# A change to a kernel

A Trainium2 kernel in raw Bass. Each change is traced through the code before it is run; then its result is given, and at the end why.

## The inputs

From the reference program:

~~~python
kernel_name = 'mk_decoder_preln_d2_seqx_r8_e7a213'
~~~

The reference program's inputs, by name, type and shape:

~~~text
x: float32 [2, 512, 128]
ctx_1024: float32 [2, 77, 128]
mask_BxSxS2_bk1: bool [2, 512, 77]
mask_Bx1x1xS2_if1: int32 [2, 1, 1, 77]
L0_attn_W_in: float32 [384, 128]
L0_attn_W_out: float32 [128, 128]
L0_attn_W_g1: float32 [128, 128]
L0_attn_W_g2: float32 [128, 128]
L0_attn_ln_w: float32 [128]
L0_xattn_Wq: float32 [128, 128]
L0_xattn_bq: float32 [128]
L0_xattn_Wk: float32 [128, 128]
L0_xattn_bk: float32 [128]
L0_xattn_Wv: float32 [128, 128]
L0_xattn_bv: float32 [128]
L0_xattn_Wo: float32 [128, 128]
L0_xattn_bo: float32 [128]
L0_ffn_Wr: float32 [128, 8]
L0_ffn_br: float32 [8]
L0_ffn_W1: float32 [8, 128, 256]
L0_ffn_W3: float32 [8, 128, 256]
L0_ffn_W2: float32 [8, 256, 128]
L1_attn_Wq: float32 [128, 128]
L1_attn_bq: float32 [128]
L1_attn_Wk: float32 [128, 128]
L1_attn_bk: float32 [128]
L1_attn_Wv: float32 [128, 128]
L1_attn_bv: float32 [128]
L1_xattn_Wq: float32 [128, 128]
L1_xattn_bq: float32 [128]
L1_xattn_Wk: float32 [128, 128]
L1_xattn_bk: float32 [128]
L1_xattn_Wv: float32 [128, 128]
L1_xattn_bv: float32 [128]
L1_xattn_Wo: float32 [128, 128]
L1_xattn_bo: float32 [128]
L1_ffn_Wr: float32 [128, 8]
L1_ffn_W1: float32 [8, 128, 512]
L1_ffn_b1: float32 [8, 512]
L1_ffn_W2: float32 [8, 512, 128]
L1_ffn_b2: float32 [8, 128]
~~~

## The kernel

This version passes the check below. Parts that the changes do not touch are left out, as marked.

~~~python
from collections import namedtuple
from contextlib import ExitStack
import numpy as np
import concourse.bass as bass
from concourse import mybir
ALU = mybir.AluOpType
ACT = mybir.ActivationFunctionType
AX = mybir.AxisListType
F32 = mybir.dt.float32
F32R = mybir.dt.float32r
BF16 = mybir.dt.bfloat16
U32 = mybir.dt.uint32
I32 = mybir.dt.int32
U8 = mybir.dt.uint8
B, S, D = 2, 512, 128
P = 128
TPB = S // P
NT = B * TPB
KEYS, H, HD = 77, 16, 8
HK = H * KEYS
NCH = -(-HK // P)
LASTR = HK - (NCH - 1) * P
NHC = 3
# ... lines 24 to 27 left out
CAP = int(S / E1 * 1.25)
LEVELS = 8
EPS = 1e-5
BIG = 1024.0
HEADS_OF_BANK = (5, 5, 6)
HEAD_BASE = (0, 5, 10)
PK = KEYS + 1
GH = 5
GROUPS = [(g * GH * HD, min(GH * HD, D - g * GH * HD)) for g in range(-(-H // GH))]
GROUP_COLS = [3 * n + P for _, n in GROUPS]
Q_WINDOWS, K_WINDOWS = (2, 0), (1, 3)
STACK_BANKS = {(0, 0): (3, 4, 6, 1), (0, 1): (5, 3, 4, 6), (1, 0): (3, 2, 1, 0), (1, 1): (5, 3, 4, 6)}
BY_DVE = (1, 3)
HLO = [min(P * c // KEYS, H - NHC) for c in range(NCH)]
XSCALE = float(HD) ** -0.5
ASCALE = float(D) ** -0.5
LN_X, LN_GLA, LN_X0, LN_F0, LN_ATT, LN_X1, LN_F1 = range(7)
LN_AT = {kb: n for n, kb in enumerate([
    (LN_X, 0), (LN_X, 1), (LN_GLA, 0), (LN_GLA, 1), (LN_X0, 0), (LN_X0, 1), (LN_F0, 0), (LN_F0, 1),
    (LN_ATT, 0), (LN_X1, 0), (LN_ATT, 1), (LN_X1, 1), (LN_F1, 0), (LN_F1, 1)])}
def norm_before(k, b):
    return max([n + 1 for (_, bb), n in LN_AT.items() if bb == b and n < LN_AT[k, b]], default=0)
LN_BEFORE = [[LN_AT[LN_X0, 1] + 1 + (i > 6) for i in range(NT + 2)],
             [LN_AT[LN_ATT, 1] + 1 + (i > 2) + (i > 6) for i in range(NT + 2)]]
UNITS = [(b, e) for b in range(B) for e in range(E0)]
LEVEL_BANK = ((5, 6), (7, 4))
VREP_BANK = (3, 1)
A_TILES = ((0,), (1, 3), (2,))
A_COLS = (S, S, 2 * P)
A_PLACE = {0: (0, 0), 1: (1, 0), 3: (1, 3 * P), 2: (2, 0)}
A_BANK = ((5, 5, 5, 5, 5, 5, 5), (5, 3, 4, 5, 6, 3, 5))
def columns(*parts):
    at, out = 0, {}
    for name, n in parts:
        out[name] = (at, n)
        at += n
    return out, at
EARLY, EARLY_N = columns(("win", 3 * D), ("wg1", D), ("wg2", D), ("wout", D), ("lnw", 1), ("ident", P))
GLA_MASK_N = LEVELS * P
WORK, WORK_N = columns(
# ... lines 68 to 75 left out
HALF, HALF_N = columns(("ident", P), ("below", P), ("ones", P), ("future", P), ("maskout", H * PK))
COPIES = 3
FILL_GLA = (10, 3, 4, 3, 4)
FILL_ROUTING = (8, 8, 4, 4)
WX = 1
def program(nc, x, early, glamask, work, half, padmask, keymask, keyrows, selection, ffn0, ffn1, out):
    ctx = ExitStack()
    with ctx:
        def sb(name, shape, dt=F32):
            return ctx.enter_context(nc.sbuf_tensor(name, shape, dt))
        X = sb("X", [P, NT, D])
        N = sb("N", [P, NT, D])
# ... lines 88 to 96 left out
        def wk(name, lo=0, n=None):
            at, size = WORK[name]
            return work_sb[:, at + lo:at + (size if n is None else lo + n)]
        def ea(name, lo=0, n=None):
            at, size = EARLY[name]
            return early_sb[:, at + lo:at + (size if n is None else lo + n)]
        def hf(name, rows=P):
            at, size = HALF[name]
            return half_sb[0:rows, at:at + size].bitcast(BF16)
        def arena(name, cols):
            offset = -(-nc.sbuf_base // 32) * 32
            return sb(name, [P, cols]), offset
# ... lines 109 to 177 left out
        bank = [ctx.enter_context(nc.psum_tensor(f"bank{i}", [P, 512], F32)) for i in range(8)]
# ... lines 179 to 184 left out
        k_hi k_lo k_pick k_stack q_mm q_hi q_lo q_pick q_stack_act q_stack_dve score score_free rmax probs_ready exp_ready pT pT_ready pv heads_r rsum_r hT hT_ready
        wo x_bias x_res
        r_mm logit top topi topf diff ediff one w1 w2 eq1 coef_p coef
        w_hi w_lo x_hi x_lo gu act hid down x_ffn act_free
# ... lines 189 to 191 left out
        s = namedtuple("Signals", names)(*[ctx.enter_context(nc.semaphore(n)) for n in names])
# ... lines 193 to 196 left out
        def total(level, b):
            if level == 0:
                return seq(decay, b)
            at = sum(NT * P >> i for i in range(1, level))
            n = S >> level
            return totals[:, at + b * n:at + (b + 1) * n]
        def window(g, w):
            f0, n = GROUPS[g]
            at = sum(GROUP_COLS[:g]) + w * n
            return pick[:, at:at + P]
# ... lines 207 to 226 left out
        def _(pool):
# ... lines 228 to 250 left out
            def values(l, b):
                pool.wait_ge(s.vr_kept, b + 1)
                m = wk("rowmask") if l == 0 else rowm1[:, b, :]
                m = m.rearrange("p (n one) -> p n one", one=1)
                pv = vrep_sb[:, b, :].rearrange("p (c l n) -> p c l n", c=NCH, l=2)[:, :, l, :]
                pool.tensor_tensor(
                    vblk[:, l, b, :, 0:HD].rearrange("p (c h) f -> p c h f", c=NCH),
                    pv.rearrange("p c (h f) -> p c h f", h=NHC),
                    m.broadcast_to([P, NCH * NHC, HD]).rearrange("p (c h) f -> p c h f", c=NCH), ALU.mult)
                pool.tensor_copy(vblk[:, l, b, :, HD:HD + 1], m).then_inc(s.vb_ready, 1)
# ... lines 261 to 279 left out
            def add_bias(l, b):
                pool.wait_ge(s.normed, LN_AT[LN_X1 if l else LN_X0, b] + 1)
                xs = X[:, b * TPB:(b + 1) * TPB, :]
                bo = wk("bo1" if l else "bo0").rearrange("p (one d) -> p one d", one=1).broadcast_to([P, TPB, D])
                pool.tensor_tensor(xs, xs, bo, ALU.add).then_inc(s.x_bias, 1)
            def attention(b):
                pool.wait_ge(s.a_max, b + 1)
                pool.partition_all_reduce(gmax[:, b:b + 1], amax[:, b, 3:4], P, bass.bass_isa.ReduceOp.max).then_inc(s.a_gmax, 1)
                pool.wait_ge(s.a_sum, b + 1)
                pool.partition_all_reduce(gsum[:, b:b + 1], asum[:, b, 3:4], P, bass.bass_isa.ReduceOp.add).then_inc(s.a_gsum, 1)
            def ones_row(b):
                pool.tensor_scalar(
                    qstack[b][:, :, :].rearrange("p g (j t) -> p (g j) t", j=TPB),
                    ident.rearrange("p (one t) -> p one t", one=1).broadcast_to([P, len(GROUPS) * TPB, P]),
                    0.0, 1.0, ALU.mult, ALU.add).then_inc(s.ones_row, 1)
# ... lines 295 to 303 left out
            for b in range(B):
                pool.wait_ge(s.x_hi, b + 1)
                pool.wait_ge(s.nT, LN_AT[LN_F0, b] + 1)
                pool.tensor_tensor(xlo[:, b, :], seq(nT, b), xhi[:, b, :], ALU.subtract).then_inc(s.x_lo, 1)
            attention(0)
# ... lines 309 to 326 left out
        def _(act):
            def ln_rstd(k, b):
                i = LN_AT[k, b]
                moments, logvar, rstd = moments2[:, i % 2], logvar2[:, i % 2], rstd2[:, i % 2]
                act.wait_ge(s.moments, i + 1)
                if i >= 2:
                    act.wait_ge(s.normed, i - 1)
                act.activation(logvar[:, :], moments[:, :, 1], ACT.Ln, bias=tiny[:, 0:1]).then_inc(s.logvar, 1)
                act.wait_ge(s.logvar, i + 1)
                act.activation(rstd[:, :], logvar[:, :], ACT.Exp, scale=-0.5).then_inc(s.rstd, 1)
            def ln_out(k, b, scale=1.0):
                act.wait_ge(s.turned, LN_AT[k, b] + 1)
                if k == LN_F0:
                    act.copy(xhi[:, b, :], bank[7][:, :]).then_inc(s.x_hi, 1)
                act.activation(seq(nT, b), bank[7][:, :], ACT.Copy, scale=scale).then_inc(s.nT, 1)
            act.wait_ge(s.setup, 1)
            act.preload_act_table_set("natural_log_exp_and_others")
            for b in range(B):
                ln_rstd(LN_X, b)
                ln_out(LN_X, b)
            for b in range(B):
# ... lines 348 to 366 left out
            for g, (f0, n) in enumerate(GROUPS):
                act.wait_ge(s.k_pick, g + 1)
                act.copy(kstack[0:3 * n, g, :], bank[2 * (g % 2)][0:3 * n, 0:nk]).then_inc(s.k_stack, 1)
            act.preload_act_table_set("natural_log_exp_and_others")
            for b in range(B):
                act.wait_ge(s.khat_T, b + 1)
                act.copy(seq(khat, b)[:, 0:3 * P], bank[2 * b][:, 0:3 * P]).then_inc(s.khat_ready, 1)
            for b in range(B):
                ln_rstd(LN_GLA, b)
                ln_out(LN_GLA, b, scale=ea("lnw"))
            def norm_hi(b):
                act.wait_ge(s.normed, LN_AT[LN_F1, b] + 1)
                act.copy(xhi[:, b, :], N[:, b * TPB:(b + 1) * TPB, :].rearrange("p j d -> p (j d)")).then_inc(s.n_hi, 1)
            def query(l, b):
                act.wait_ge(s.q_mm, 2 * l + b + 1)
                if 2 * l + b:
                    act.wait_ge(s.q_pick, len(GROUPS) * (2 * l + b))
                act.activation(qhi[:, :], bank[5][:, :], ACT.Identity, bias=wk(f"bq{l}")).then_inc(s.q_hi, 1)
            def stack(l, b, g):
                n = GROUPS[g][1]
                act.wait_ge(s.q_pick, len(GROUPS) * (2 * l + b) + g + 1)
                if l:
                    act.wait_ge(s.ones_row, b + 1)
                act.copy(qstack[b][0:3 * n, g, :], bank[STACK_BANKS[l, b][g]][0:3 * n, :]).then_inc(s.q_stack_act, 1)
            def attention(b, part):
                if part == 0:
                    act.wait_ge(s.a_qk, 2 * b + 1)
                    act.activation(seq(aqT, b), bank[A_BANK[b][0]][:, :], ACT.Identity, bias=wk("abq")).then_inc(s.a_q, 1)
                elif part == 1:
                    act.wait_ge(s.a_qk, 2 * b + 2)
                    act.activation(seq(akT, b), bank[A_BANK[b][1]][:, :], ACT.Identity, bias=wk("abk")).then_inc(s.a_k, 1)
                elif part < 5:
                    k = part - 2
                    act.wait_ge(s.a_score, 3 * b + k + 1)
                    act.copy(expo[:, b, k, 0:A_COLS[k]], bank[A_BANK[b][3 + k]][:, 0:A_COLS[k]]).then_inc(s.a_raw, 1)
                else:
                    act.wait_ge(s.a_gmax, b + 1)
                    act.mul(nmax[:, b:b + 1], gmax[:, b:b + 1], -ASCALE).then_inc(s.a_nmax, 1)
                    act.wait_ge(s.a_nmax, b + 1)
                    for k, n in enumerate(A_COLS):
                        act.activation(expo[:, b, k, 0:n], expo[:, b, k, 0:n], ACT.Exp, bias=nmax[:, b:b + 1],
                                       scale=ASCALE, accum_out=asum[:, b, k:k + 1]).then_inc(s.a_exp, 1)
            def router_exp(b):
                cf = coef[:, b * TPB:(b + 1) * TPB, :]
                act.wait_ge(s.b_shift, b + 1)
                act.activation(cf, cf, ACT.Exp).then_inc(s.b_exp, 1)
            def cross(l):
                for i in range(NT + 2):
                    if i == TPB:
                        stack(l, 1, 0)
                        stack(l, 1, 2)
                    if l == 0:
                        if i == 2:
                            ln_out(LN_X0, 1)
                        if i == 7:
                            ln_out(LN_F0, 0)
                    else:
                        if i == 0:
                            ln_out(LN_ATT, 1)
                            attention(1, 0)
                            attention(1, 1)
                        if i == 3:
                            ln_out(LN_X1, 1)
                        if i == 7:
                            ln_out(LN_F1, 0)
                        if i == 8:
                            norm_hi(0)
                    for k in range(3):
                        if k == 2 and i >= 2:
                            g = l * NT + i - 2
                            act.wait_ge(s.hT, g + 1)
                            act.activation(headsT[:, :], bank[7][:, 0:P], ACT.Identity, bias=wk(f"bv{l}")).then_inc(s.hT_ready, 1)
                        if 1 <= i <= NT:
                            g = l * NT + i - 1
                            if g and k == 0:
                                act.wait_ge(s.pv, g)
                            act.wait_ge(s.pT, 3 * g + k + 1)
                            pt = bank[3 + (3 * g + k) % 2]
                            if k < 2:
                                act.copy(ptT[:, 4 * k:4 * k + 4, :].rearrange("p c q -> p (c q)"), pt[:, :]).then_inc(s.pT_ready, 1)
                            else:
                                act.copy(ptT[:, 8, :], pt[:, 0:P])
                                act.copy(ptT[0:LASTR, 9, :], pt[0:LASTR, P:2 * P]).then_inc(s.pT_ready, 1)
                    if i == TPB - 1:
                        query(l, 1)
                    if (l, i) == (1, 1):
                        attention(1, 5)
                    if i < NT:
                        g = l * NT + i
                        act.wait_ge(s.probs_ready, 3 * g + 3)
                        act.activation(probs[:, g % 2, :], probs[:, g % 2, :], ACT.Exp, scale=XSCALE).then_inc(s.exp_ready, 1)
                    if l == 0:
                        if i == 0:
                            ln_rstd(LN_X0, 1)
                        if i == 5:
                            ln_rstd(LN_F0, 0)
                    if l == 1:
                        if i == 5:
                            ln_rstd(LN_F1, 0)
                        if i == 0:
                            for part in range(2, 5):
                                attention(1, part)
                        if i == 2:
                            ln_rstd(LN_X1, 1)
                        if i == 8:
                            router_exp(0)
            ln_rstd(LN_X0, 0)
            ln_out(LN_X0, 0)
            query(0, 0)
            stack(0, 0, 0)
            stack(0, 0, 2)
            cross(0)
            act.wait_ge(s.diff, 1)
            act.activation(two[:, 1, 0:TPB], two[:, 0, 0:TPB], ACT.Exp).then_inc(s.ediff, 1)
            for i in range(len(UNITS)):
                for u in range(C0 * i, C0 * i + C0):
                    act.wait_ge(s.gu, u + 1)
                    if u >= 2:
                        act.wait_ge(s.hid, u - 1)
                    act.activation(gact[:, u % 2, :], bank[2 * (u % 2)][:, :], ACT.Silu).then_inc(s.act, 1)
                    if (i, u % C0) == (E0 + 2, 0):
                        attention(0, 0)
                    if (i, u % C0) == (E0 + 2, 1):
                        attention(0, 1)
                    if (i, u % C0) == (E0 + 3, 0):
                        attention(0, 2)
                    if (i, u % C0) == (E0 + 3, 1):
                        attention(0, 3)
                    if (i, u % C0) == (E0 + 4, 0):
                        attention(0, 4)
                    if (i, u % C0) == (E0 + 6, 1):
                        ln_out(LN_X1, 0)
                    if (i, u % C0) == (E0 + 7, 1):
                        query(1, 0)
                if i == 0:
                    act.preload_act_table_set("natural_log_exp_and_others")
                    ln_rstd(LN_F0, 1)
                if i == 1:
                    ln_out(LN_F0, 1)
                if i == 2:
                    act.preload_act_table_set("natural_log_exp_and_others")
                    act.wait_ge(s.diff, 2)
                    act.activation(two[:, 1, TPB:NT], two[:, 0, TPB:NT], ACT.Exp).then_inc(s.ediff, 1)
                if i == E0:
                    act.preload_act_table_set("natural_log_exp_and_others")
                    ln_rstd(LN_ATT, 0)
                if i == E0 + 1:
                    ln_out(LN_ATT, 0)
                if i == E0 + 4:
                    act.preload_act_table_set("natural_log_exp_and_others")
                    attention(0, 5)
                if i == E0 + 5:
                    act.preload_act_table_set("natural_log_exp_and_others")
                    ln_rstd(LN_X1, 0)
            stack(1, 0, 0)
            stack(1, 0, 2)
            act.preload_act_table_set("natural_log_exp_and_others")
            ln_rstd(LN_ATT, 1)
            cross(1)
            def dispatched(b):
                for hf_ in range(2):
                    act.wait_ge(s.xd, 2 * b + hf_ + 1)
                    act.copy(xd[:, 4 * hf_:4 * hf_ + 4, b, :],
                             bank[hf_][:, 0:4 * CAP].rearrange("p (e c) -> p e c", e=4)).then_inc(s.xd_ready, 1)
            ln_rstd(LN_F1, 1)
            norm_hi(1)
            ln_out(LN_F1, 1)
            router_exp(1)
            dispatched(0)
            dispatched(1)
            for n in range(E1 * B):
                e, b = n // B, n % B
                act.wait_ge(s.dpT, n + 1)
                act.copy(dpT[:, b, e, :], bank[b][0:CAP, :]).then_inc(s.dpT_ready, 1)
        @block.vector
        def _(dve):
            def ln_moments(k, b, src):
                i = LN_AT[k, b]
                stats, moments = stats2[:, i % 2], moments2[:, i % 2]
                if i >= 2:
                    dve.wait_ge(s.normed, i - 1)
                for j in range(TPB):
                    last = dve.bn_stats(stats[:, j, :], src[:, b * TPB + j, :])
                last.then_inc(s.stats, 1)
                dve.wait_ge(s.stats, i + 1)
                for j in range(TPB):
                    last = dve.bn_aggr(moments[:, j, :], stats[:, j, :])
                last.then_inc(s.moments, 1)
            def ln_norm(k, b, src):
                i = LN_AT[k, b]
                moments, rstd = moments2[:, i % 2], rstd2[:, i % 2]
                dve.wait_ge(s.rstd, i + 1)
                if norm_before(k, b):
                    dve.wait_ge(s.turned, norm_before(k, b))
                for j in range(TPB):
                    last = dve.tensor_scalar(N[:, b * TPB + j, :], src[:, b * TPB + j, :], moments[:, j, 0:1],
                                             rstd[:, j:j + 1], ALU.subtract, ALU.mult)
                last.then_inc(s.normed, 1)
            def ln(k, b, src):
                ln_moments(k, b, src)
                ln_norm(k, b, src)
            dve.memset(tiny[:, :], EPS).then_inc(s.setup, 1)
            dve.wait_ge(s.x_in0, 16)
            ln(LN_X, 0, X)
            dve.wait_ge(s.x_in1, 16)
            ln(LN_X, 1, X)
            for b in range(B):
                dve.wait_ge(s.sigq, b + 1)
                dve.tensor_tensor(seq(qp, b), bank[0][:, :], seq(sig, b), ALU.mult).then_inc(s.q_ready, 1)
            dve.wait_ge(s.glam_in, 16)
            dve.wait_ge(s.A_zero, 1)
            for lv in range(LEVELS):
                for b in range(B):
                    i = B * lv + b
                    dve.wait_ge(s.level_mm, i + 1)
                    if lv == 0:
                        dve.wait_ge(s.f_ready, b + 1)
                        dve.tensor_tensor(seq(qp, b), seq(qp, b), seq(decay, b), ALU.mult).then_inc(s.qp_step, 1)
                    else:
                        seg = 1 << (lv - 1)
                        if lv >= 2:
                            dve.wait_ge(s.tot_step, B * (lv - 2) + b + 1)
                        dve.wait_ge(s.qp_step, i - B + 1)
                        qv = seq(qp, b).rearrange("p (n two g) -> p n two g", two=2, g=seg)[:, :, 1, :]
                        left = total(lv - 1, b).rearrange("p (n two) -> p n two", two=2)[:, :, 0]
                        left = left.rearrange("p (n one) -> p n one", one=1).broadcast_to([P, S // (2 * seg), seg])
                        dve.tensor_tensor(qv, qv, left, ALU.mult).then_inc(s.qp_step, 1)
                    if lv:
                        dve.wait_ge(s.level_kept, i - B + 1)
                    dve.copy_predicated(
                        seq(A, b).rearrange("p (j t) -> p j t", j=TPB),
                        tile(glam, lv).rearrange("p (one t) -> p one t", one=1).broadcast_to([P, TPB, P]).bitcast(U32),
                        bank[LEVEL_BANK[lv % 2][b]][:, :].rearrange("p (j t) -> p j t", j=TPB)).then_inc(s.level_kept, 1)
                if lv == 1:
                    dve.wait_ge(s.k_hi, 1)
                    for l in range(2):
                        cols = slice(l * B * PK, (l + 1) * B * PK)
                        last = dve.scalar_tensor_tensor(out=qlo[:, cols], in0=bank[2][:, cols], scalar=wk(f"bk{l}"), in1=qhi[:, cols],
                                                        op0=ALU.add, op1=ALU.subtract)
                    last.then_inc(s.k_lo, 1)
            for c in range(3):
                for b in range(B):
                    dve.wait_ge(s.upd, 3 * (b + 1))
                    u = bank[2 * b][:, c * P:(c + 1) * P]
                    if c == 0:
                        dve.tensor_copy(state[:, b, 0, :], u).then_inc(s.state_ready, 1)
                    else:
# ... lines 614 to 632 left out
            def query_rest(l, b):
                dve.wait_ge(s.q_hi, 2 * l + b + 1)
                dve.scalar_tensor_tensor(out=qlo[:, :], in0=bank[5][:, :], scalar=wk(f"bq{l}"), in1=qhi[:, :],
                                         op0=ALU.add, op1=ALU.subtract).then_inc(s.q_lo, 1)
            def stack(l, b):
                for g in BY_DVE:
                    n = GROUPS[g][1]
                    dve.wait_ge(s.q_pick, len(GROUPS) * (2 * l + b) + g + 1)
                    if l:
                        dve.wait_ge(s.ones_row, b + 1)
                    dve.tensor_copy(qstack[b][0:3 * n, g, :], bank[STACK_BANKS[l, b][g]][0:3 * n, :]).then_inc(s.q_stack_dve, 1)
            def gated(b):
                dve.wait_ge(s.o_ready, b + 1)
                dve.wait_ge(s.gate_ready, b + 1)
                dve.tensor_tensor(seq(og, b), bank[5 + b][:, :], seq(gate, b), ALU.mult).then_inc(s.og_ready, 1)
            def add_gla(b):
                dve.wait_ge(s.p_out, b + 1)
                xs = X[:, b * TPB:(b + 1) * TPB, :].rearrange("p j d -> p (j d)")
                dve.tensor_tensor(xs, xs, bank[2 * b][:, :], ALU.add).then_inc(s.x_gla, 1)
            gated(0)
            dve.wait_ge(s.og_ready, 1)
            ln_moments(LN_GLA, 0, ogv)
            gated(1)
            ln_norm(LN_GLA, 0, ogv)
            dve.wait_ge(s.og_ready, B)
            ln_moments(LN_GLA, 1, ogv)
            ln_norm(LN_GLA, 1, ogv)
            add_gla(0)
            dve.wait_ge(s.x_gla, 1)
            ln_moments(LN_X0, 0, X)
            ln_norm(LN_X0, 0, X)
            add_gla(1)
            query_rest(0, 0)
            stack(0, 0)
            def router(k, b):
                n = B * k + b
                tb = slice(b * TPB, (b + 1) * TPB)
                dve.wait_ge(s.r_mm, n + 1)
                lg = bank[5][:, 0:TPB * E0].rearrange("p (j e) -> p j e", j=TPB)
                if k == 0:
                    dve.tensor_tensor(logits[:, tb, :], lg, wk("br0").rearrange("p (one e) -> p one e", one=1).broadcast_to([P, TPB, E0]),
                                      ALU.add).then_inc(s.logit, 1)
                else:
                    dve.tensor_copy(logits[:, tb, :], lg).then_inc(s.logit, 1)
                dve.wait_ge(s.logit, n + 1)
                for j in range(TPB):
                    last = dve.max(top[:, b * TPB + j, :], logits[:, b * TPB + j, :])
                last.then_inc(s.top, 1)
                dve.wait_ge(s.top, n + 1)
                if k == 0:
                    dve.tensor_tensor(two[:, 0, tb], top[:, tb, 1], top[:, tb, 0], ALU.subtract).then_inc(s.diff, 1)
                else:
                    dve.tensor_tensor(coef[:, tb, :], logits[:, tb, :], top[:, tb, 0:1].broadcast_to([P, TPB, E1]),
                                      ALU.subtract).then_inc(s.b_shift, 1)
                for j in range(TPB):
                    last = dve.max_index(topi[:, b * TPB + j, :], top[:, b * TPB + j, :], logits[:, b * TPB + j, :])
                last.then_inc(s.topi, 1)
                dve.wait_ge(s.topi, n + 1)
                dve.tensor_copy(topf[:, tb, :], topi[:, tb, 0:2]).then_inc(s.topf, 1)
                dve.wait_ge(s.topf, n + 1)
                ex = wk("experts").rearrange("p (one e) -> p one e", one=1).broadcast_to([P, TPB, E0])
                for r in range(2):
                    last = dve.tensor_tensor(sel[:, r, tb, :], ex, topf[:, tb, r:r + 1].broadcast_to([P, TPB, E0]), ALU.is_equal)
                last.then_inc(s.eq1, 1)
                dve.wait_ge(s.eq1, n + 1)
            def softmax_two(b):
                tb = slice(b * TPB, (b + 1) * TPB)
                dve.wait_ge(s.ediff, b + 1)
                dve.tensor_scalar(two[:, 2, tb], two[:, 1, tb], 1.0, None, ALU.add).then_inc(s.one, 1)
                dve.wait_ge(s.one, b + 1)
                dve.reciprocal(two[:, 0, tb], two[:, 2, tb]).then_inc(s.w1, 1)
                dve.wait_ge(s.w1, b + 1)
                dve.tensor_tensor(two[:, 2, tb], two[:, 0, tb], two[:, 1, tb], ALU.mult).then_inc(s.w2, 1)
                dve.wait_ge(s.w2, b + 1)
                for r, w in ((0, 0), (1, 2)):
                    last = dve.tensor_tensor(sel[:, r, tb, :], sel[:, r, tb, :],
                                             two[:, w, tb].rearrange("p (j one) -> p j one", one=1).broadcast_to([P, TPB, E0]), ALU.mult)
                last.then_inc(s.coef_p, 1)
                dve.wait_ge(s.coef_p, b + 1)
                dve.tensor_tensor(coef[:, tb, :], sel[:, 0, tb, :], sel[:, 1, tb, :], ALU.add).then_inc(s.coef, 1)
            def chosen(b):
                tb = slice(b * TPB, (b + 1) * TPB)
                dve.tensor_tensor(selh[:, tb, :], sel[:, 0, tb, :], sel[:, 1, tb, :], ALU.add).then_inc(s.selh, 1)
            def softmax_all(b):
                tb = slice(b * TPB, (b + 1) * TPB)
                dve.wait_ge(s.b_exp, b + 1)
                dve.tensor_reduce(two[:, 0, tb], coef[:, tb, :], AX.X, ALU.add).then_inc(s.b_sum, 1)
                dve.wait_ge(s.b_sum, b + 1)
                dve.reciprocal(two[:, 1, tb], two[:, 0, tb]).then_inc(s.b_rec, 1)
                dve.wait_ge(s.b_rec, b + 1)
                dve.tensor_tensor(coef[:, tb, :], coef[:, tb, :], two[:, 1, tb].rearrange("p (j one) -> p j one", one=1).broadcast_to([P, TPB, E1]),
                                  ALU.mult).then_inc(s.b_prob, 1)
                dve.wait_ge(s.b_prob, b + 1)
                dve.wait_ge(s.pos, b + 1)
                dve.wait_ge(s.selh, b + 1)
                dve.scalar_tensor_tensor(out=slot[:, tb, :], in0=selh[:, tb, :], scalar=-BIG,
                                         in1=bank[5][:, 0:TPB * E1].rearrange("p (j e) -> p j e", j=TPB),
                                         op0=ALU.mult, op1=ALU.add).then_inc(s.slot, 1)
            def dispatch_rows(b, tiles):
                dve.wait_ge(s.slot, b + 1)
                for j in range(b * TPB + tiles[0], b * TPB + tiles[1]):
                    dve.tensor_tensor(disp[:, j, :, :],
                                      wk("slots").rearrange("p (one c) -> p one c", one=1).broadcast_to([P, E1, CAP]),
                                      slot[:, j, :].rearrange("p (e one) -> p e one", one=1).broadcast_to([P, E1, CAP]),
                                      ALU.is_equal).then_inc(s.disp, 1)
            def attention(b, part):
                if part == 0:
                    dve.wait_ge(s.a_v, b + 1)
                    dve.tensor_tensor(av_sb[:, b * TPB:(b + 1) * TPB, :], bank[A_BANK[b][2]][:, :].rearrange("p (j d) -> p j d", j=TPB),
                                      wk("abv").rearrange("p (one d) -> p one d", one=1).broadcast_to([P, TPB, D]),
                                      ALU.add).then_inc(s.av_ready, 1)
                elif part == 1:
                    for k, n in enumerate(A_COLS):
                        dve.wait_ge(s.a_raw, 3 * b + k + 1)
                        dve.tensor_reduce(amax[:, b, k:k + 1], expo[:, b, k, 0:n], AX.X, ALU.max).then_inc(s.a_pmax, 1)
                    dve.wait_ge(s.a_pmax, 3 * b + 3)
                    dve.tensor_reduce(amax[:, b, 3:4], amax[:, b, 0:3], AX.X, ALU.max).then_inc(s.a_max, 1)
                elif part == 2:
                    dve.wait_ge(s.a_exp, 3 * b + 3)
                    dve.tensor_reduce(asum[:, b, 3:4], asum[:, b, 0:3], AX.X, ALU.add).then_inc(s.a_sum, 1)
                else:
                    dve.wait_ge(s.a_gsum, b + 1)
                    dve.reciprocal(rtot[:, b:b + 1], gsum[:, b:b + 1]).then_inc(s.a_rtot, 1)
                    dve.wait_ge(s.a_rtot, b + 1)
                    dve.wait_ge(s.a_pv, b + 1)
                    xs = X[:, b * TPB:(b + 1) * TPB, :].rearrange("p j d -> p (j d)")
                    dve.scalar_tensor_tensor(out=xs, in0=bank[A_BANK[b][6]][:, :], scalar=rtot[:, b:b + 1], in1=xs,
                                             op0=ALU.mult, op1=ALU.add).then_inc(s.x_att, 1)
            def cross(l):
                for i in range(NT + 2):
                    if l == 1 and i == NT + 1:
                        softmax_all(0)
                        dispatch_rows(0, (0, 1))
                    if i == TPB:
                        stack(l, 1)
                    if i < NT:
                        g = l * NT + i
                        if g >= 2:
                            dve.wait_ge(s.pT, 3 * (g - 1))
                        for k, (n, h0) in enumerate(zip(HEADS_OF_BANK, HEAD_BASE)):
                            dve.wait_ge(s.score, 3 * g + k + 1)
                            sc = bank[k][:, 0:n * PK].rearrange("p (h k) -> p h k", h=n)[:, :, 0:KEYS]
                            dve.tensor_reduce(rowmax[:, h0:h0 + n], sc, AX.X, ALU.max).then_inc(s.rmax, 1)
                            dve.wait_ge(s.rmax, 3 * g + k + 1)
                            dve.tensor_tensor(
                                probs[:, g % 2, h0 * KEYS:(h0 + n) * KEYS].rearrange("p (h k) -> p h k", h=n), sc,
                                rowmax[:, h0:h0 + n].rearrange("p (h one) -> p h one", one=1).broadcast_to([P, n, KEYS]),
                                ALU.subtract).then_inc(s.probs_ready, 1)
                    if i == TPB - 1:
                        query_rest(l, 1)
                    if (l, i) == (1, NT):
                        router(1, 0)
                        chosen(0)
                    if 1 <= i <= NT:
                        g = l * NT + i - 1
                        dve.wait_ge(s.pv, g + 1)
                        pvv = bank[6][:, 0:H * (HD + 1)].rearrange("p (h f) -> p h f", h=H)
                        if g:
                            dve.wait_ge(s.heads_r, g)
                        dve.reciprocal(rsum[:, :], pvv[:, :, HD]).then_inc(s.rsum_r, 1)
                        dve.wait_ge(s.rsum_r, g + 1)
                        if g:
                            dve.wait_ge(s.hT, g)
                        dve.tensor_tensor(heads[:, :, :], pvv[:, :, 0:HD],
                                          rsum[:, :].rearrange("p (h one) -> p h one", one=1).broadcast_to([P, H, HD]),
                                          ALU.mult).then_inc(s.heads_r, 1)
                    if i >= 2:
                        g = l * NT + i - 2
                        dve.wait_ge(s.wo, g + 1)
                        dve.wait_ge(s.x_bias, B * l + (i - 2) // TPB + 1)
                        dve.tensor_tensor(X[:, i - 2, :], X[:, i - 2, :], bank[7][:, P:2 * P], ALU.add).then_inc(s.x_res, 1)
                    if l == 0:
                        if i == 0:
                            dve.wait_ge(s.x_gla, B)
                            ln_moments(LN_X0, 1, X)
                        if i == 1:
                            ln_norm(LN_X0, 1, X)
                        if i == 5:
                            dve.wait_ge(s.x_res, TPB)
                            ln_moments(LN_F0, 0, X)
                        if i == 6:
                            ln_norm(LN_F0, 0, X)
                        if i == 8:
                            router(0, 0)
                    else:
                        if i == 0:
                            attention(1, 0)
                            attention(1, 1)
                        if i == 1:
                            attention(1, 2)
                        if i == 2:
                            attention(1, 3)
                            dve.wait_ge(s.x_att, B)
                            ln(LN_X1, 1, X)
                        if i == 5:
                            dve.wait_ge(s.x_res, NT + TPB)
                            ln_moments(LN_F1, 0, X)
                        if i == 6:
                            ln_norm(LN_F1, 0, X)
            cross(0)
            softmax_two(0)
            dve.wait_ge(s.coef, 1)
            for i in range(len(UNITS) + 1):
                if i < len(UNITS):
                    for c in range(C0):
                        u = C0 * i + c
                        dve.wait_ge(s.act, u + 1)
                        if i >= 2:
                            dve.wait_ge(s.down, i - 1)
                        dve.tensor_tensor(hid[:, i % 2, c, :], bank[2 * (u % 2) + 1][:, :], gact[:, u % 2, :], ALU.mult).then_inc(s.hid, 1)
                if i >= 1:
                    b, e = UNITS[i - 1]
                    dve.wait_ge(s.down, i)
                    if i >= 2:
                        dve.wait_ge(s.x_ffn, i - 1)
                    for j in range(TPB):
                        t = b * TPB + j
                        last = dve.scalar_tensor_tensor(out=X[:, t, :], in0=bank[4][:, j * P:(j + 1) * P],
                                                        scalar=coef[:, t, e:e + 1], in1=X[:, t, :], op0=ALU.mult, op1=ALU.add)
                    last.then_inc(s.x_ffn, 1)
                if i == 0:
                    dve.wait_ge(s.x_res, NT)
                    ln(LN_F0, 1, X)
                if i == 2:
                    router(0, 1)
                if i == 3:
                    softmax_two(1)
                    dve.wait_ge(s.coef, B)
                if i == E0:
                    dve.wait_ge(s.x_ffn, E0)
                    ln_moments(LN_ATT, 0, X)
                    ln_norm(LN_ATT, 0, X)
                if i == E0 + 2:
                    attention(0, 0)
                if i == E0 + 4:
                    attention(0, 1)
                if i == E0 + 5:
                    attention(0, 2)
                    attention(0, 3)
                    dve.wait_ge(s.x_att, 1)
                    ln_moments(LN_X1, 0, X)
                if i == E0 + 5:
                    ln_norm(LN_X1, 0, X)
                if i == E0 + 7:
                    query_rest(1, 0)
            stack(1, 0)
            dve.wait_ge(s.x_ffn, len(UNITS))
            ln(LN_ATT, 1, X)
            cross(1)
            dve.wait_ge(s.x_res, 2 * NT)
            ln_moments(LN_F1, 1, X)
            dispatch_rows(0, (1, 2))
            ln_norm(LN_F1, 1, X)
            dispatch_rows(0, (2, TPB))
            router(1, 1)
            chosen(1)
            softmax_all(1)
            dispatch_rows(1, (0, TPB))
            for e in range(E1 + 1):
                if e < E1:
                    for c in range(C1):
                        q = e * C1 + c
                        dve.wait_ge(s.h_mm, q // 2 + 1)
                        if e >= 2 and c == 0:
                            dve.wait_ge(s.y_mm, B * (e - 1))
                        last = dve.tensor_scalar(h1[:, e % 2, c, :], bank[2 + c // 2][:, (c % 2) * B * CAP:(c % 2 + 1) * B * CAP],
                                                 wk("b1", q, 1), 0.0, ALU.add, ALU.max)
                        if c % 2:
                            last.then_inc(s.h_ready, 1)
                if e >= 1:
                    for b in range(B):
                        n = B * (e - 1) + b
                        dve.wait_ge(s.y_mm, n + 1)
                        if e - 1 >= 2:
                            dve.wait_ge(s.comb, e - 2)
                        dve.tensor_tensor(y1[:, (e - 1) % 2, b, :], bank[4 + b][0:CAP, 0:D],
                                          wk("b2", (e - 1) * D, D)[0:CAP, :], ALU.add).then_inc(s.y_ready, 1)
            for b in range(B):
                dve.wait_ge(s.comb, E1 + b)
                xs = X[:, b * TPB:(b + 1) * TPB, :].rearrange("p j d -> p (j d)")
                dve.tensor_tensor(xs, xs, bank[6 + b][:, :], ALU.add).then_inc(s.final, 1)
        @block.tensor
        def _(pe):
            def mm(o, l, r, start=True, stop=True, **kw):
                return pe.matmul(o, lhsT=l, rhs=r, start=start, stop=stop, **kw)
            def warm(n, o):
                for _ in range(n):
                    mm(o[:, 0:512], hf("ident"), half_sb[:, 0:512].bitcast(BF16))
            def ln(k, b, residuals=0):
                i = LN_AT[k, b]
                pe.wait_ge(s.normed, i + 1)
                if i:
                    pe.wait_ge(s.nT, i)
                if residuals:
                    pe.wait_ge(s.x_res, residuals)
                for j in range(TPB):
                    last = pe.transpose(bank[7][:, j * P:(j + 1) * P], N[:, b * TPB + j, :], ident)
                last.then_inc(s.turned, 1)
            def turned(k, b):
                pe.wait_ge(s.nT, LN_AT[k, b] + 1)
            pe.wait_ge(s.early_in, 16)
            ln(LN_X, 0)
            for b in range(B):
                turned(LN_X, b)
                if b:
                    pe.wait_ge(s.k_ready, b)
                mm(bank[1][:, :], ea("win", 2 * D, D), seq(nT, b)).then_inc(s.p_lg, 1)
                if b:
                    pe.wait_ge(s.q_ready, b)
                mm(bank[0][:, :], ea("win", D, D), seq(nT, b)).then_inc(s.p_q, 1)
                if b:
                    pe.wait_ge(s.g1_ready, b)
                mm(bank[2][:, :], ea("wg1"), seq(nT, b)).then_inc(s.p_g1, 1)
                if b == 0:
                    ln(LN_X, 1)
                if b:
                    pe.wait_ge(s.v_ready, b)
                for j in range(TPB):
                    last = mm(bank[3][:, j * P:(j + 1) * P], tile(nT, b * TPB + j), ea("win", 0, D))
                last.then_inc(s.p_v, 1)
                pe.wait_ge(s.g1_ready, b + 1)
                if b:
                    pe.wait_ge(s.gate_ready, b)
                for j in range(TPB):
                    last = mm(bank[4][:, j * P:(j + 1) * P], tile(g1T, b * TPB + j), ea("wg2"))
                last.then_inc(s.p_gate, 1)
            for lv in range(LEVELS):
                for b in range(B):
                    i = B * lv + b
                    if lv == 0:
                        pe.wait_ge(s.k_ready, b + 1)
                        pe.wait_ge(s.q_ready, b + 1)
                    else:
# ... lines 966 to 1027 left out
            for b in range(B):
                warm(FILL_GLA[b], bank[4])
                ln(LN_GLA, b)
                turned(LN_GLA, b)
                for j in range(TPB):
                    last = mm(bank[2 * b][:, j * P:(j + 1) * P], tile(nT, b * TPB + j), ea("wout"))
                last.then_inc(s.p_out, 1)
            def query(l, b):
                turned(LN_X1 if l else LN_X0, b)
                mm(bank[5][:, :], wk(f"wq{l}"), seq(nT, b)).then_inc(s.q_mm, 1)
            def stack(l, b):
                pe.wait_ge(s.q_lo, 2 * l + b + 1)
                for g in range(len(GROUPS)):
                    o = bank[STACK_BANKS[l, b][g]][:, :]
                    mm(o, window(g, Q_WINDOWS[0]), qhi[:, :], stop=False)
                    mm(o, window(g, Q_WINDOWS[1]), qlo[:, :], start=False).then_inc(s.q_pick, 1)
            def router(l, b):
                turned(LN_F1 if l else LN_F0, b)
                for j in range(TPB):
                    last = mm(bank[5][:, j * E0:(j + 1) * E0], tile(nT, b * TPB + j), wk(f"wr{l}"))
                last.then_inc(s.r_mm, 1)
            def attention(b, part):
                o = bank[A_BANK[b][part]]
                if part == 0:
                    turned(LN_ATT, b)
                    mm(o[:, :], wk("aq"), seq(nT, b)).then_inc(s.a_qk, 1)
                elif part == 1:
                    if b == 0:
                        pe.wait_ge(s.a_q, b + 1)
                    mm(o[:, :], wk("ak"), seq(nT, b)).then_inc(s.a_qk, 1)
                elif part == 2:
                    if b == 0:
                        pe.wait_ge(s.a_k, b + 1)
                    for j in range(TPB):
                        last = mm(o[:, j * P:(j + 1) * P], tile(nT, b * TPB + j), wk("av"))
                    last.then_inc(s.a_v, 1)
                elif part < 6:
                    k = part - 3
                    if k == 0:
                        pe.wait_ge(s.a_k, b + 1)
                        if b == 0:
                            pe.wait_ge(s.av_ready, b + 1)
                    elif b == 0:
                        pe.wait_ge(s.a_raw, 3 * b + k)
                    for kt in A_TILES[k]:
                        at, n, q0 = A_PLACE[kt][1], S - kt * P, b * S + kt * P
                        ok = o[:, at:at + n]
                        mm(ok[:, 0:P], tile(akT, b * TPB + kt), aqT[:, q0:q0 + P], stop=False)
                        last = mm(ok[:, 0:P], hf("ident"), hf("future"), start=False)
                        if n > P:
                            last = mm(ok[:, P:n], tile(akT, b * TPB + kt), aqT[:, q0 + P:q0 + n])
                    last.then_inc(s.a_score, 1)
                else:
                    pe.wait_ge(s.a_exp, 3 * b + 3)
                    pe.wait_ge(s.av_ready, b + 1)
                    for j in range(TPB):
                        for kt in range(j + 1):
                            k, at = A_PLACE[kt]
                            c = at + (j - kt) * P
                            last = mm(o[:, j * P:(j + 1) * P], expo[:, b, k, c:c + P], av_sb[:, b * TPB + kt, :],
                                      start=(kt == 0), stop=(kt == j))
                    last.then_inc(s.a_pv, 1)
            def cross(l):
                for i in range(NT + 2):
# ... lines 1092 to 1117 left out
                    if l == 0:
                        if i == 2:
                            ln(LN_X0, 1, done)
                        if i == 7:
                            ln(LN_F0, 0, done)
                        if i == 8:
                            router(0, 0)
                    else:
                        if i == 0:
                            warm(4, bank[5])
                            ln(LN_ATT, 1)
                            for part in range(6):
                                attention(1, part)
# ... lines 1131 to 1135 left out
                        if i == 3:
                            ln(LN_X1, 1, done)
                        if i == 7:
                            ln(LN_F1, 0, done)
                        if i == 8:
                            router(1, 0)
                    for k in range(3):
                        if k == 2 and i >= 2:
                            g = l * NT + i - 2
                            pe.wait_ge(s.heads_r, g + 1)
                            if g:
                                pe.wait_ge(s.x_res, g)
                            pe.wait_ge(s.nT, LN_BEFORE[l][i])
                            pe.transpose(bank[7][:, 0:P], heads[:, :, :].rearrange("p h f -> p (h f)"), ident).then_inc(s.hT, 1)
# ... lines 1150 to 1183 left out
            def positions(b):
                pe.wait_ge(s.selh, b + 1)
                for j in range(TPB):
                    for i in range(j + 1):
                        last = mm(bank[5][:, j * E1:(j + 1) * E1], hf("below") if i == j else hf("ones"), selh[:, b * TPB + i, :],
                                  start=(i == 0), stop=(i == j))
                last.then_inc(s.pos, 1)
            pe.wait_ge(s.x_gla, 1)
            warm(FILL_GLA[2], bank[4])
            ln(LN_X0, 0)
            warm(FILL_GLA[3], bank[4])
            query(0, 0)
# ... lines 1196 to 1204 left out
            for i in range(len(UNITS) + 1):
                if i < len(UNITS):
                    b, e = UNITS[i]
                    for c in range(C0):
# ... lines 1209 to 1221 left out
                        if (i, c) == (1, 1):
                            ln(LN_F0, 1, NT)
                        if (i, c) == (2, 1):
                            pe.wait_ge(s.logit, 1)
                            router(0, 1)
                        if (i, c) == (E0 + 1, 1):
                            ln(LN_ATT, 0)
                            pe.wait_ge(s.logit, 2)
                        if (i, c) == (E0 + 2, 0):
# ... lines 1231 to 1241 left out
                        if (i, c) == (E0 + 6, 1):
                            ln(LN_X1, 0)
                        if (i, c) == (E0 + 7, 1):
                            query(1, 0)
# ... lines 1246 to 1273 left out
            warm(FILL_ROUTING[0], bank[2])
            ln(LN_F1, 1, 2 * NT)
            warm(FILL_ROUTING[1], bank[2])
            router(1, 1)
            dispatch(0)
            warm(FILL_ROUTING[2], bank[2])
# ... lines 1280 to 1321 left out
def constants():
# ... lines 1323 to 1337 left out
    def put(name, a):
        at, n = HALF[name]
        half[:a.shape[0], at:at + n] = a
# ... lines 1341 to 1344 left out
    put("maskout", np.tile(-1e18 * np.eye(KEYS, PK), (1, H)))
# ... lines 1346 to 1350 left out
def kernel(**a):
# ... lines 1352 to 1357 left out
    def pack(index, total, values):
        out = np.zeros((P, total), np.float32)
        for name, (at, n) in index.items():
            out[:, at:at + n] = values[name]
        return out
# ... lines 1363 to 1365 left out
    ctxT = [np.tile(a["ctx_1024"][b].T, (1, 3)) for b in range(B)]
# ... lines 1367 to 1390 left out
    args = [nc.dram_tensor(f"in_{n}", v.shape, mybir.dt.from_np(v.dtype), kind="ExternalInput").ap() for n, v in arrays.items()]
    out = nc.dram_tensor("out", (B, S, D), F32, kind="ExternalOutput").ap()
# ... lines 1393 to 1396 left out
~~~

## The check

Each version is built for the chip and then run in the instruction-level simulator with its race detector on. The run must end, and the outputs must be finite and agree with the reference within bounds. A version can fail by a data race, a semaphore race, a deadlock, NaN or inf, wrong values, a read of memory that it has not written, or a refusal by the build. The simulator fills memory that was never written with NaN and refuses most reads of bytes that still belong to an earlier tile. The race detector takes semaphore waits and drains, with what follows from them, as order. Queue order serves between TensorE's matmuls and transposes, except in the row-tile case below; on another engine it does not order a compute instruction's write after an earlier compute instruction's read, whatever the distance. It also counts as data races, when nothing orders them, two engines on one PSUM bank and 32-partition quadrant, reads included; two matmuls from different row tiles of one tiling mode into one bank and quadrant; and two Pool instructions in which different Q7 cores both read or both write the same 16 partitions, the cores being counted from each operand's start partition. A wait on an engine's compute instruction covers its earlier compute instructions. Most reads of SBUF or PSUM bytes last written under another tensor's name are refused, padding included.

## Change 1, to the kernel above

~~~diff
--- before.py
+++ after.py
@@ -478,6 +478,7 @@
             cross(0)
             act.wait_ge(s.diff, 1)
             act.activation(two[:, 1, 0:TPB], two[:, 0, 0:TPB], ACT.Exp).then_inc(s.ediff, 1)
+            ln_rstd(LN_F0, 1)
             for i in range(len(UNITS)):
                 for u in range(C0 * i, C0 * i + C0):
                     act.wait_ge(s.gu, u + 1)
@@ -498,9 +499,6 @@
                         ln_out(LN_X1, 0)
                     if (i, u % C0) == (E0 + 7, 1):
                         query(1, 0)
-                if i == 0:
-                    act.preload_act_table_set("natural_log_exp_and_others")
-                    ln_rstd(LN_F0, 1)
                 if i == 1:
                     ln_out(LN_F0, 1)
                 if i == 2:
@@ -780,9 +778,10 @@
                                 ALU.subtract).then_inc(s.probs_ready, 1)
                     if i == TPB - 1:
                         query_rest(l, 1)
-                    if (l, i) == (1, NT):
-                        router(1, 0)
-                        chosen(0)
+                    if i == NT:
+                        router(l, 0)
+                        if l:
+                            chosen(0)
                     if 1 <= i <= NT:
                         g = l * NT + i - 1
                         dve.wait_ge(s.pv, g + 1)
@@ -812,8 +811,6 @@
                             ln_moments(LN_F0, 0, X)
                         if i == 6:
                             ln_norm(LN_F0, 0, X)
-                        if i == 8:
-                            router(0, 0)
                     else:
                         if i == 0:
                             attention(1, 0)
@@ -851,8 +848,7 @@
                                                         scalar=coef[:, t, e:e + 1], in1=X[:, t, :], op0=ALU.mult, op1=ALU.add)
                     last.then_inc(s.x_ffn, 1)
                 if i == 0:
-                    dve.wait_ge(s.x_res, NT)
-                    ln(LN_F0, 1, X)
+                    ln_norm(LN_F0, 1, X)
                 if i == 2:
                     router(0, 1)
                 if i == 3:
~~~

### Trace

1. The hunks, in order.
   - ACT, after `cross(0)`: `ln_rstd(LN_F0, 1)` is added before the UNITS loop. It touches `moments2`, `logvar2`, `rstd2` and the semaphores `moments`, `normed`, `logvar`, `rstd`.
   - ACT, inside the loop at `i == 0`: a table preload and the old `ln_rstd(LN_F0, 1)` go.
   - DVE `cross`: `router(l, 0)` now runs at `i == NT` for both layers, with `chosen(0)` only for l = 1. For l = 0 it touches bank 5, `logits`, `top`, `two`, `topi`, `topf`, `sel`.
   - DVE `cross`, l = 0: the `router(0, 0)` at `i == 8`, late in the trip, goes.
   - DVE UNITS loop, `i == 0`: `dve.wait_ge(s.x_res, NT)` and `ln(LN_F0, 1, X)` become `ln_norm(LN_F0, 1, X)` alone.

2. Constants. B = 2, S = 512 and P = 128 give TPB = 4 and NT = 8. `LN_AT` numbers the norms as (X,0)=0, (X,1)=1, (GLA,0)=2, (GLA,1)=3, (X0,0)=4, (X0,1)=5, (F0,0)=6, (F0,1)=7, (ATT,0)=8. The changed norm therefore has i = 7 and uses slot 1 of the two-slot buffers.

3. Router move, layer 0. Does DVE at i = 8 wait on something that PE gives only after DVE has gone further? `router` starts with `dve.wait_ge(s.r_mm, 1)`. PE runs `router(0, 0)` at its own i = 8, ahead of the `for k in range(3)` loop holding the heads transpose. That PE router needs `s.nT` >= 7, from ACT's `ln_out(LN_F0, 0)` at the start of ACT's i = 7, which needs `turned` 7. The transpose, `ln(LN_F0, 0, done)` at PE i = 7, needs `normed` 7, which DVE gave at i = 6. The value of `done` and lines 1092 to 1117 are left out. By the end of trip 7 DVE has posted `x_res` 6 and `heads_r` 7. Layer 1 has the same printed shape with router at `i == NT` on DVE. No printed line makes a cycle here.

4. Router move, data. Who else touches bank 5 near there? In layer 0, `query(0, 1)` writes it on PE at some earlier point, and `STACK_BANKS[0, 1]` = (5, 3, 4, 6) puts group 0 of the stack there, read by ACT at i = 4. PE's router write is not moved. The DVE read still follows it through `r_mm`. `logits`, `top`, `topi`, `topf` and `sel` for token tiles 0 to 3 have no other printed reader in trip 8. `two[:, 0, 0:4]` is read by ACT only behind `act.wait_ge(s.diff, 1)`. Each step in `router` keeps its own wait (`logit`, `top`, `topi`, `topf`, `eq1`), so moving the block breaks no internal order. This part holds.

5. ACT table preload removed. `ln_rstd` uses Ln and Exp. The set loaded before is `natural_log_exp_and_others`, and `cross(0)` prints only Exp, Identity and copies. The Silu calls come later, in the loop. The Trainium skill's ScalarE page on activation LUTs says that one set holds both exp and ln, so the added call, sitting before the first Silu, needs no switch. Whether the first Silu gets its load without an explicit preload is unchanged by the diff.

6. The added `ln_rstd(LN_F0, 1)`: are its waits satisfiable? With i = 7 it issues `act.wait_ge(s.moments, 8)`, then `act.wait_ge(s.normed, 6)`. The second is met by (X0,1), the sixth norm. The first needs eight increments of `moments`.

7. Who increments `moments`? Only `last.then_inc(s.moments, 1)` in `ln_moments`. The calls on the DVE queue, in order:
   - `ln(LN_X, 0, X)` gives 1 and `ln(LN_X, 1, X)` gives 2.
   - `ln_moments(LN_GLA, 0, ogv)` gives 3 and `ln_moments(LN_GLA, 1, ogv)` gives 4.
   - `ln_moments(LN_X0, 0, X)` gives 5.
   - In `cross(0)`, i = 0: `ln_moments(LN_X0, 1, X)` gives 6. At i = 5: `ln_moments(LN_F0, 0, X)` gives 7.
   - For (F0,1), the removed `ln(LN_F0, 1, X)` was moments plus norm. The replacement is `ln_norm` only, and no hunk adds `ln_moments(LN_F0, 1, X)`.

   Could a left-out line supply it? The omitted DVE part, lines 614 to 632, lies in the GLA section before `query_rest`, ahead of the cross pass, and the diff does not alter it. In the passing version every index was produced exactly once by printed calls, so nothing hidden adds an eighth.

8. Could a later DVE call bring the count to 8? The next is `ln_moments(LN_ATT, 0, X)` at UNITS i = E0, far along the queue. To get there DVE must pass i = 0, whose first line is `dve.wait_ge(s.act, 1)`. `s.act` is incremented by ACT's Silu inside the UNITS loop, and ACT stands before that loop on `moments` >= 8. DVE waits on ACT and ACT waits on DVE.

9. The state at the stop. ACT passes `diff` >= 1, posts `ediff` 1, then blocks on `moments` >= 8 with the value 7. DVE finishes `cross(0)`, runs `softmax_two(0)` since `ediff` is 1, passes `coef` >= 1, and blocks on `act` >= 1 with the value 0. PE reaches at most `ln(LN_F0, 1, NT)` at (1, 1), which needs `normed` 8 while it is 7. No other engine increments `moments` or `act` in the printed text.

10. Would another fault surface first? `ln_norm(LN_F0, 1, X)` would have read slot 1 of `moments2` with the old (X0,1) statistics, giving wrong values, but it sits behind `rstd` >= 8 and is never reached. Even with ACT released, `ln_moments(LN_ATT, 0, X)` has i = 8 and waits `stats` >= 9, while its own increment would be only the eighth, so DVE would block on itself. The dropped `x_res` wait protects a statistics read that no longer exists.

11. Weighing. The router move closes on the printed lines, and the table set is right. The missing moments call is certain on every schedule: a count of 7 against a wait for 8, with the next producer behind a wait on the blocked engine. The forecast is a deadlock between ACT and DVE at the start of the first expert pass.

Verdict before the run: it deadlocks (chance of passing: 2 in 100).

### Result

The version deadlocked.

~~~text
DeadlockException: Deadlock detected!
simulate(): machine quiescent with 7 timeline(s) still parked — deadlock:
  Core 0: ACT waits for DVE, DVE waits for ACT.
  Core 0: ACT is stuck at I-443 (EventSemaphore, just before kernel.py:334): moments (Sem111) is 7 and must be >= 8. DVE I-1399 (BNStatsAggregate, kernel.py:551) would add 1, but comes 103 instructions after I-1256, where DVE is stuck; 5 more instructions would add to it.
  Core 0: DVE is stuck at I-1256 (TensorTensor, kernel.py:839): act (Sem199) is 0 and must be >= 1. ACT I-448 (Activation, kernel.py:487) would add 1, but comes 4 instructions after I-443, where ACT is stuck; 31 more instructions would add to it.
  Core 0: SP is stuck at I-76 (DMACopy, kernel.py:220): gu (Sem198) is 2 and must be >= 32. PE I-2719 (Matmult, kernel.py:913) would add 1, but comes 6 instructions after I-2713, where PE is stuck; 29 more instructions would add to it.
  Core 0: PL is stuck at I-201 (EventSemaphore, just before kernel.py:307): x_hi (Sem196) is 1 and must be >= 2. ACT I-458 (TensorCopy, kernel.py:340) would add 1, but comes 10 instructions after I-443, where ACT is stuck.
  Core 0: PE is stuck at I-2713 (EventSemaphore, just before kernel.py:913): hid (Sem200) is 0 and must be >= 1. DVE I-1256 (TensorTensor, kernel.py:839) would add 1, but DVE is stuck at it; 31 more instructions would add to it.
~~~

## Trying a fix

Step 7 found it: "moments (Sem111) is 7 and must be >= 8" is the missing moments call of (F0,1), and "act (Sem199) is 0" is step 8's other half. The call goes before `softmax_two(0)`, ahead of every `act` wait, with the `x_res` wait restored.

~~~diff
--- before.py
+++ after.py
@@ -828,4 +828,6 @@
                             ln_norm(LN_F1, 0, X)
             cross(0)
+            dve.wait_ge(s.x_res, NT)
+            ln_moments(LN_F0, 1, X)
             softmax_two(0)
             dve.wait_ge(s.coef, 1)
~~~

The eighth `moments` increment now needs only `x_res` 8 and `normed` 6, both given by the end of `cross(0)`, so ACT can reach its Silu calls. The `x_res` wait orders the statistics after the last residual writes, and `normed` 6 frees slot 1. `stats` counts 8 again, so (ATT,0) finds its 9. The remaining risk is the router move: the run passed it without deadlock, but left-out lines could still touch its data. Chance of passing: 91 in 100.

The patched version passed the check.

The pass confirms that ACT and DVE clear the stop and that the router move keeps its order in the simulator; the patched version was not run on a chip. It cures the fault: the statistics are computed for the right norm. The moments call now stands ahead of `softmax_two(0)`, before the expert pass. The place after `softmax_two(0)`, before the UNITS loop, would also serve, since ACT posts `ediff` before `ln_rstd`. No run tested a hunk alone.

## Why change 1 failed

The deciding rule comes from the code: a wait needs a producer that is not queued behind a wait that only a later instruction of the waiting engine can meet. Before the change, ACT issued the first Silu calls ahead of `ln_rstd(LN_F0, 1)`, and `ln(LN_F0, 1, X)` supplied the moments. The Trainium skill's page on debugging hangs lists unsatisfiable semaphore waits as a cause, so a chip would hang too (not run).

The trace in hindsight. The forecast was right. Steps 7 and 8 decided it.

Step 5 is false in "prints only Exp, Identity and copies": `cross(0)` also calls `ln_rstd(LN_X0, 1)` and `ln_rstd(LN_F0, 0)`, which use Ln. The named set holds both.

Step 10 is incomplete in "protects a statistics read that no longer exists": the removed wait also covered the read of X in `ln_norm`, which stays. The stale statistics and the short `stats` count that the step foresaw are absent from the patched version, which restores the call and the wait.

Step 3 rested partly on lines left out. The patched version keeps `router(l, 0)` at `i == NT`, and the pass settles that doubt for the simulator.

To carry over. When a combined call is split and one half is moved or dropped, count the increments of each semaphore that the dropped half made, and check that the needed one comes before any wait that only a later instruction of the waiting engine can meet.
